# A change to a kernel

A Trainium2 kernel in raw Bass. Each change is traced through the code before it is run; then its result is given, and at the end why.

## The inputs

From the reference program:

~~~python
kernel_name = 'mk_decoder_preln_d1_seqx_r2_945b1c'
~~~

The reference program's inputs, by name, type and shape:

~~~text
x: float32 [4, 1024, 512]
ctx_1024: float32 [4, 64, 512]
mask_Bx1xSxS2_ik1: int32 [4, 1, 1024, 64]
L0_attn_W_qkv: float32 [512, 1536]
L0_attn_W_out: float32 [512, 512]
L0_attn_b_out: float32 [512]
L0_xattn_Wq: float32 [512, 512]
L0_xattn_bq: float32 [512]
L0_xattn_Wk: float32 [512, 512]
L0_xattn_bk: float32 [512]
L0_xattn_Wv: float32 [512, 512]
L0_xattn_bv: float32 [512]
L0_xattn_Wo: float32 [512, 512]
L0_ffn_w1: float32 [512, 2048]
L0_ffn_b1: float32 [2048]
L0_ffn_w2: float32 [2048, 512]
L0_ffn_b2: float32 [512]
~~~

## The kernel

This version passes the check below. Parts that the changes do not touch are left out, as marked.

~~~python
import concourse.bass as bass
from concourse import mybir
from contextlib import ExitStack
P = 128
BATCH, SEQ, E = 4, 1024, 512
EC = E // P
TILE = 512
NB = TILE // P
TILES = BATCH * SEQ // TILE
TILES_PER_BATCH = SEQ // TILE
KEYS = 64
HEADS, HEAD_DIM = 16, 32
PAIRS = HEADS // 2
# ... lines 14 to 18 left out
SELF_SCALE = float(E) ** -0.5
CROSS_SCALE = float(HEAD_DIM) ** -0.5
MASKED = -3.0e38
WARM_UP = 8
# ... lines 23 to 38 stand in the diff
FIRST_BANK = (0, 1, 5, 3)
def decoder_layer_program(nc, x, ctxT, mask, wqkvT, woutT, b_out, xwqT, bq, xwkT, bk, xwvT, bv, xwoT,
                          w1, b1, w2, b2, out):
    fp32, fp32r, i32 = mybir.dt.float32, mybir.dt.float32r, mybir.dt.int32
    ALU, ACT, AX = mybir.AluOpType, mybir.ActivationFunctionType, mybir.AxisListType
    def product(pe, out_ap, lhs, rhs, start, stop):
        pe.matmul(out_ap, lhs[1], rhs[0], start=start, stop=False)
        pe.matmul(out_ap, lhs[0], rhs[1], start=False, stop=False)
        return pe.matmul(out_ap, lhs[0], rhs[0], start=False, stop=stop)
    def f(ap):
        return ap.bitcast(fp32)
    def cols(n, width=P):
        return slice(n * width, (n + 1) * width)
# ... lines 52 to 57 left out
    with whole:
        def names(stack):
            def sb(name, shape, dt=fp32):
                return stack.enter_context(nc.sbuf_tensor(name, shape, dt))
            def pair(name, shape):
                return sb(name + "_hi", shape, fp32r), sb(name + "_lo", shape, fp32r)
            def sem(name):
                return stack.enter_context(nc.semaphore(name))
            return sb, pair, sem
        def at(hl, *index):
            return tuple(part[(slice(None),) + index] for part in hl)
        sb, pair, sem = names(whole)
        bank = [whole.enter_context(nc.psum_tensor(f"bank{i}", [P, TILE], fp32)) for i in range(8)]
        ident = sb("ident", [P, P])
        resid = sb("resid", [P, 2, NB, E])
        zn = sb("zn", [P, NB, E])
        zT_parts = sb("zT", [P, 2, EC, TILE], fp32r)
        zT = zT_parts[:, 0, :, :], zT_parts[:, 1, :, :]
        raws = sb("raws", [P, 2 * STAGES, E])
# ... lines 77 to 80 left out
        mv1, mv2, mv3 = sb("mv1", [P, NB, 2]), sb("mv2", [P, NB, 2]), sb("mv3", [P, NB, 2])
        ve1, ve2, ve3 = sb("ve1", [P, NB]), sb("ve2", [P, NB]), sb("ve3", [P, NB])
        rstd1, rstd2, rstd3 = sb("rstd1", [P, NB]), sb("rstd2", [P, NB]), sb("rstd3", [P, NB])
# ... lines 84 to 93 left out
        ln1, ln2, ln3 = (tuple(sem(f"{n}_{what}") for what in ("stats", "mv", "ve", "rstd", "ready"))
                         for n in ("ln1", "ln2", "ln3"))
        z1_ready, z2_ready, z3_ready = ln1[4], ln2[4], ln3[4]
        z1T_done, z1T_hi, z1T_lo = sem("z1T_done"), sem("z1T_hi"), sem("z1T_lo")
        z2T_done, z2T_hi, z2T_lo = sem("z2T_done"), sem("z2T_hi"), sem("z2T_lo")
# ... lines 99 to 101 left out
        proj_done, x2_ready = sem("proj_done"), sem("x2_ready")
        def chunks(ap):
            return ap.rearrange("p (c t) -> p c t", c=EC)
# ... lines 105 to 117 left out
        def norm_rows(dve, rows_of, mv, rstd, ln, t):
            dve.wait_ge(ln[3], t + 1)
            for i in range(NB):
                dve.tensor_scalar(zn[:, i, :], rows_of(i), mv[:, i, 0:1], rstd[:, i:i + 1],
                                  ALU.subtract, ALU.mult).then_inc(ln[4], 1)
        def transposed_rows(pe, ready, t, i, to_bank, done):
            pe.wait_ge(ready, NB * t + i + 1)
            for c in range(EC):
                last = pe.transpose(bank[to_bank][:, cols(c)], zn[:, i, cols(c)], ident[:, :])
            last.then_inc(done, 1)
        def transpose_high(act, i, from_bank, done, made, t):
            act.wait_ge(done, NB * t + i + 1)
            act.activation(zT[0][:, :, cols(i)], chunks(bank[from_bank][:, :]), ACT.Copy).then_inc(made, 1)
# ... lines 131 to 134 left out
        def transposed_chunks(pe, t, first_bank):
            pe.wait_ge(z1_ready, NB * (t + 1))
            for c in range(EC):
                for i in range(NB):
                    last = pe.transpose(bank[first_bank + c][:, cols(i)], zn[:, i, cols(c)], ident[:, :])
# ... lines 140 to 163 left out
        def second_residual(dve, b, i, slot, banks=PROJ_BANK):
            dve.wait_ge(proj_done, NB * b + i + 1)
            dve.tensor_tensor(resid[:, slot, i, :], bank[banks[i]][:, :], resid[:, slot, i, :], ALU.add
                              ).then_inc(x2_ready, 1)
        QUADS = P // SQUARE
# ... lines 169 to 175 left out
        with layer:
            sb, pair, sem = names(layer)
# ... lines 178 to 180 left out
            wqk = weight_views(0)
# ... lines 182 to 189 left out
            attn = pair("attn", [P, 4, TILE])
# ... lines 191 to 196 left out
            values_done, values_added = sem("values_done"), sem("values_added")
            bias_loaded = sem("bias_loaded")
            z1_cols = sb("z1_cols", [P, EC, TILE])
            values = [z1_cols[:, b, :] for b in range(BATCH)]
            ahead = [raws[:, i, :] for i in range(NB)]
            turned = raws[:, 0:NB, :].rearrange("p n e -> p (n e)").rearrange(
                "p (c q i t) -> p (c q) i t", c=EC, q=QUADS, i=NB)
# ... lines 204 to 209 stand in the diff
                return part_[:, c, :].rearrange("p (i r t) -> p i r t", r=QUADS, i=NB)
            RAWS = 2 * NB
            def raw(n):
# ... lines 213 to 218 left out
            def stats_ahead(dve, n, blocks):
                for i in blocks:
                    dve.wait_ge(ahead_loaded[i], 16 * n)
                dve.nop(nofuse=True)
                for i in blocks:
                    dve.bn_stats(stats1[:, i, :], ahead[i]).then_inc(ln1[0], 1)
            def aggregate(dve, n, mv, ln):
                dve.wait_ge(ln1[0], NB * (n + 1))
                dve.nop(nofuse=True)
                for i in range(NB):
                    dve.bn_aggr(mv[:, i, :], stats1[:, i, :]).then_inc(ln[1], 1)
# ... lines 230 to 236 left out
            with setup:
                sb, pair, sem = names(setup)
                PARTS = 8
# ... lines 240 to 257 left out
                with nc.Block() as block:
# ... lines 259 to 357 left out
                    def _(pe):
                        def fold(first_chunk, banks, done):
                            for c in range(EC):
# ... lines 361 to 366 left out
                                for m in range(EC):
                                    pe.matmul(bank[banks + m][:, :], part[1][:, n % PARTS, cols(m)],
                                              part[0][:, (n + 1) % PARTS, :], start=False, stop=False)
                                    last = pe.matmul(bank[banks + m][:, :], part[0][:, n % PARTS, cols(m)],
# ... lines 371 to 391 left out
                        for b in range(BATCH):
                            for c in range(EC // 2, EC):
                                last = value_share(b, c)
                            last.then_inc(values_done, 1)
            both = ExitStack()
# ... lines 397 to 410 stand in the diff
                mask_loaded, mask_ready = sem("mask_loaded"), sem("mask_ready")
                y_done, s1_done, v_done, pT_done, pv_done = (
                    sem("y_done"), sem("s1_done"), sem("v_done"), sem("pT_done"), sem("pv_done"))
                q_done, s2_done, o_done = sem("q_done"), sem("s2_done"), sem("o_done")
                y_hi, v_hi, pT_hi, q_hi, o_hi = sem("y_hi"), sem("v_hi"), sem("pT_hi"), sem("q_hi"), sem("o_hi")
                y_lo, v_lo, pT_lo, q_lo, o_lo = sem("y_lo"), sem("v_lo"), sem("pT_lo"), sem("q_lo"), sem("o_lo")
# ... lines 417 to 419 left out
                s2_masked, attn_full, attn_lo = sem("s2_masked"), sem("attn_full"), sem("attn_lo")
                keys_done, keys_out, keys_stored = sem("keys_done"), sem("keys_out"), sem("keys_stored")
                kv_loaded, kv_hi, kv_ready = sem("kv_loaded"), sem("kv_hi"), sem("kv_ready")
                x_biased, x1_ready = sem("x_biased"), sem("x1_ready")
# ... lines 424 to 443 left out
                def pipeline(engine, step, last_step, peeled=0):
                    step(0, None, 0)
                    step(1, 0, 1)
                    with engine.Fori(0, (TILES - 2 - peeled) // 2) as n:
                        for u in range(2):
                            step(2 * n + u + 2, 2 * n + u + 1, u)
                    for t in range(TILES - peeled, TILES):
                        step(t, t - 1, t % 2)
                    last_step(TILES - 1)
# ... lines 453 to 459 stand in the diff
                    return not (isinstance(a, int) and a >= TILES - 2)
                with nc.Block() as block:
                    @block.sync
                    def _(sp):
# ... lines 464 to 474 left out
                        for b in range(BATCH):
                            sp.wait_ge(values_added, b + 1)
                            sp.dma_start(values_dram[b, :, :], values[b]).then_inc(values_stored, 16)
                        sp.dma_start(b2_row[:, :], b2.partition_broadcast(P)).then_inc(b_loaded, 16)
                        def step(a, b, par):
                            if b is not None:
                                sp.wait_ge(kv_ready, len(BLOCKS) * (b + 1))
                                load_kv(b + 1)
                            if more(a):
# ... lines 484 to 499 stand in the diff
                            if b is not None:
                                sp.wait_ge(s2_masked, PAIRS * (b + 1))
                                load_mask(b + 1)
                            if b is None:
                                sp.wait_ge(keys_out, EC)
                                sp.dma_start(keys_dram.rearrange("b p n -> p b n"),
                                             keysT.rearrange("p b c k -> p b (c k)")).then_inc(keys_stored, 16)
                            if isinstance(a, int) and a == TILES - 1:
                                for i in range(NB):
                                    sp.wait_ge(x1_ready, NB * a + i + 1)
                                    sp.dma_start(x_in[:, i, :], x2_dram[i, :, :]).then_inc(x_loaded[i], 16)
                            else:
# ... lines 512 to 529 stand in the diff
                    @block.gpsimd
                    def _(pool):
                        def silu_low(b, j):
                            pool.wait_ge(attn_full, PAIRS * b + j + 1)
                            pool.tensor_tensor(attn[1][:, j % 4, :], act_in[:, j % 3, :], f(attn[0][:, j % 4, :]),
                                               ALU.subtract).then_inc(attn_lo, 1)
                        def step(a, b, par):
# ... lines 537 to 542 left out
                            else:
                                pool.wait_ge(z2_ready, NB * a)
# ... lines 545 to 559 left out
                        def last_step(b):
# ... lines 561 to 565 left out
                    def _(act):
                        def y_high(a, m):
                            act.wait_ge(y_done, EC * a + m + 1)
                            act.activation(yv[0][:, m, :], bank[y_bank(a, m)][:, :], ACT.Copy).then_inc(y_hi, 1)
# ... lines 570 to 580 left out
                        def keys_high(b):
                            act.wait_ge(kv_loaded, 32 * (b + 1))
                            for hi, source in SECOND + [(hi, source) for (hi, _), source in BLOCKS]:
                                act.activation(hi, source, ACT.Copy).then_inc(kv_hi, 1)
                        def q_high(b, m):
                            act.wait_ge(q_done, EC * b + m + 1)
# ... lines 587 to 589 left out
                        def z1_high_now(a):
                            act.wait_ge(z1_moved, MOVES * a)
                            act.wait_ge(v_done, NB * a)
                            for c in range(EC):
                                z1_high(c)
                        def z1_high(c):
                            act.activation(by_blocks(zT[0], c), by_quads(c), ACT.Copy).then_inc(z1T_hi, 1)
                        def step(a, b, par):
                            if b is not None:
# ... lines 599 to 616 stand in the diff
                            act.wait_ge(s1_bias, a + 1)
                            for i in range(NB):
                                act.activation(prob[:, i, :], prob[:, i, :], ACT.Exp, bias=nbias[:, i:i + 1],
# ... lines 620 to 631 left out
                            act.activation(probT[0][:, :], bank[PROB_BANK][:, :], ACT.Copy).then_inc(pT_hi, 1)
                            if b is not None:
# ... lines 634 to 636 left out
                                silu(b, 7)
                                o_high(b, 2)
# ... lines 639 to 662 stand in the diff
                                q_high(b, m)
                            silu(b, 0)
# ... lines 665 to 679 left out
                            w1_high(act, 0)
                            w1_high(act, 1)
                            o_high(b, 2, LAST_OUT_BANK)
                            o_high(b, 3, LAST_OUT_BANK)
                            transpose_high(act, 3, FIRST_BANK[3], z3T_done, z3T_hi, 0)
                        pipeline(act, step, last_step)
                    @block.vector
                    def _(dve):
                        def low(hl, m, from_bank, hi_made, made, value):
                            dve.wait_ge(hi_made, value)
                            dve.tensor_tensor(hl[1][:, m, :], bank[from_bank][:, :], f(hl[0][:, m, :]),
                                              ALU.subtract).then_inc(made, 1)
                        def v_low(a, i):
                            low(yv, i, VALUE_BANK[i], v_hi, v_lo, NB * a + i + 1)
                        def y_low(a, m):
                            low(yv, m, y_bank(a, m), y_hi, y_lo, EC * a + m + 1)
                        def add_values():
                            dve.wait_ge(bias_loaded, 64)
                            for b in range(BATCH):
                                dve.wait_ge(values_done, b + 1)
                                dve.tensor_tensor(values[b], bank[b][:, :], bv_row[:, :], ALU.add
                                                  ).then_inc(values_added, 1)
                        def o_low(b, m, banks=OUT_BANK):
                            low(qo, m, banks[m], o_hi, o_lo, EC * b + m + 1)
                        def q_low(b, m):
                            for n, r in enumerate(HALVES):
                                dve.wait_ge(q_hi, 2 * (EC * b + m) + n + 1)
                                dve.scalar_tensor_tensor(qo[n][HALVES[1 - n], m, :], bank[m][r, :],
                                                         bq_col[r, m:m + 1], f(qo[n][r, m, :]), ALU.add,
                                                         ALU.subtract).then_inc(q_lo, 1)
                        def mask_scores(b, j, banks=SCORE_BANK):
                            dve.wait_ge(s2_done, PAIRS * b + j + 1)
                            if j >= 3:
                                dve.wait_ge(attn_lo, PAIRS * b + j - 2)
                            dve.scalar_tensor_tensor(act_in[:, j % 3, :], bank[banks[j]][:, :], CROSS_SCALE,
                                                     mask_f[:, :], ALU.mult, ALU.mult).then_inc(s2_masked, 1)
                        def x1_rows(i, par):
                            return resid[:, par, i, :]
                        def start_step(b):
                            dve.wait_ge(kv_hi, len(SECOND + BLOCKS) * b + len(SECOND) + HEADS_PER_CHUNK)
                            for (hi, lo), source in BLOCKS[:HEADS_PER_CHUNK]:
                                dve.tensor_tensor(lo, source, f(hi), ALU.subtract).then_inc(kv_ready, 1)
                        def z1_low(a, c):
                            dve.wait_ge(z1T_hi, EC * a + c + 1)
# ... lines 724 to 734 stand in the diff
                                    dve.transpose(turned[:, :, i, :], zn[:, i, :].rearrange(
                                        "p (b f) -> p b f", f=SQUARE)).then_inc(z1_turned, 1)
# ... lines 737 to 740 left out
                        def values_low(b):
                            dve.wait_ge(kv_hi, len(SECOND + BLOCKS) * (b + 1))
                            for (hi, lo), source in BLOCKS[HEADS_PER_CHUNK:]:
                                dve.tensor_tensor(lo, source, f(hi), ALU.subtract).then_inc(kv_ready, 1)
                        def step(a, b, par):
                            if b is not None:
# ... lines 747 to 750 left out
                                if more(a) and not first(b):
                                    rows_ahead(a + 1, b)
                                q_low(b, 0)
                                q_low(b, 1)
                                if not first(b):
# ... lines 756 to 768 stand in the diff
                                if first(b):
                                    values_low(b)
                                turn(a, range(2))
                                mask_scores(b, 3)
                            else:
                                add_values()
# ... lines 775 to 794 stand in the diff
                                dve.tensor_tensor(prob[:, i, :], self_scores(i, 0), causal[:, :], ALU.add
                                                  ).then_inc(s1_large, 1)
                            for i in range(NB):
                                dve.wait_ge(s1_large, NB * a + i + 1)
                                dve.tensor_tensor(prob[:, i, :], self_scores(i, 1), prob[:, i, :], ALU.add
                                                  ).then_inc(s1_masked, 1)
                            dve.wait_ge(s1_masked, NB * (a + 1))
                            dve.reduce_max(nmax[:, :], prob[:, :, :], AX.X, negate=True).then_inc(s1_max, 1)
# ... lines 803 to 832 left out
                            for i in range(NB):
                                dve.wait_ge(pv_done, NB * a + i + 1)
                                if b is not None and not first(b):
# ... lines 836 to 844 stand in the diff
                                if b is not None and i in (1, 2):
                                    o_low(b, i + 1)
                                dve.bn_stats(stats[:, i, :], x1_rows(i, par)).then_inc(ln2[0], 1)
                            dve.wait_ge(ln2[0], NB * (a + 1))
# ... lines 849 to 886 stand in the diff
                            q_low(b, 1)
                            mask_now(b)
# ... lines 889 to 911 left out
                    def _(pe):
                        def project(to_bank, lhs, rhs, done):
                            for c in range(EC):
                                last = product(pe, bank[to_bank][:, :], lhs(c), rhs(c), c == 0, c == EC - 1)
                            last.then_inc(done, 1)
                        def y_rows(a, m):
                            project(y_bank(a, m), lambda c: at(wqk, c, cols(m)), lambda c: at(zT, c), y_done)
                        def value_rows(i):
                            project(VALUE_BANK[i], lambda c: at(zT, c, cols(i)), lambda c: at(wvo, c), v_done)
                        def cross_scores(m, banks=SCORE_BANK):
                            for n in range(2):
# ... lines 923 to 925 left out
                                pe.matmul(bank[banks[j]][:, :], kb_hi[:, j, :], qo[n][:, m, :],
                                          start=False, stop=True).then_inc(s2_done, 1)
                        def cross_output(b, m, banks=OUT_BANK):
                            pe.wait_ge(attn_lo, PAIRS * b + 2 * m + 2)
                            for n in range(2):
                                j = 2 * m + n
# ... lines 932 to 938 stand in the diff
                                last.then_inc(proj_done, 1)
# ... lines 940 to 984 stand in the diff
                                              zT_parts[:, :, c, cols(i)], start=c == 0, stop=False)
                                    last = pe.matmul(self_scores(i, 1), yv[1][:, c, cols(i)],
                                                     zT[0][:, c, cols(i)], start=False, stop=c == EC - 1)
                                if i % 2 == 1:
                                    last.then_inc(s1_done, 1)
                            if b is not None:
                                pe.wait_ge(s2_masked, PAIRS * b + 3)
                            value_rows(1)
                            if b is not None:
                                pe.wait_ge(kv_ready, len(BLOCKS) * (b + 1))
                                pe.wait_ge(s2_masked, PAIRS * b + 4)
# ... lines 996 to 1004 left out
                            for i in range(NB):
                                last = pe.transpose(bank[PROB_BANK][:, cols(i)], prob[:, i, :], ident[:, :])
                            last.then_inc(pT_done, 1)
                            if b is not None:
                                for i in (2, 3):
# ... lines 1010 to 1016 stand in the diff
                                pe.wait_ge(s2_masked, PAIRS * (b + 1))
                            for i in range(NB):
                                pe.wait_ge(v_lo, NB * a + max(i, 1) + 1)
                                product(pe, bank[BLOCK_BANK[i]][:, :], at(probT, cols(i)), at(yv, i), True, True
                                        ).then_inc(pv_done, 1)
                            if b is not None:
                                cross_output(b, 2)
# ... lines 1024 to 1034 stand in the diff
                                        last = product(pe, key_chunk(m), at(wk, c, cols(m)),
# ... lines 1036 to 1055 stand in the diff
                            pe.wait_ge(q_lo, 2 * (EC * b + 1))
                            cross_scores(0, LAST_SCORE_BANK)
                            queries(b, [3])
                            pe.wait_ge(x2_ready, NB * b)
                            pe.wait_ge(q_lo, 2 * (EC * b + 2))
# ... lines 1061 to 1063 left out
                            pe.wait_ge(q_lo, 2 * (EC * b + 3))
                            pe.wait_ge(s2_masked, PAIRS * b + 2)
# ... lines 1066 to 1068 left out
                            pe.wait_ge(q_lo, 2 * (EC * b + 4))
# ... lines 1070 to 1072 left out
                            pe.wait_ge(s2_masked, PAIRS * b + 6)
# ... lines 1074 to 1078 left out
                            pe.wait_ge(s2_masked, PAIRS * (b + 1))
                            pe.wait_ge(o_lo, EC * b + 2)
                            for i in range(NB):
                                output_share(i, 1, LAST_PROJ_BANK)
                            cross_output(b, 2, LAST_OUT_BANK)
                            cross_output(b, 3, LAST_OUT_BANK)
                            transposed_rows(pe, z3_ready, 0, 3, FIRST_BANK[3], z3T_done)
                            for c in (2, 3):
                                pe.wait_ge(o_lo, EC * b + c + 1)
                                for i in range(NB):
                                    output_share(i, c, LAST_PROJ_BANK)
                        pipeline(pe, step, last_step)
        feed = ExitStack()
        with feed:
            sb, pair, sem = names(feed)
            w2p = pair("w2p", [P, FC, E])
            hid = pair("hid", [P, 4, TILE])
            gelu_out = sb("gelu_out", [P, 2, TILE])
            z3_cols = sb("z3_cols", [P, EC, TILE])
# ... lines 1098 to 1113 left out
            with nc.Block() as block:
                @block.sync
                def _(sp):
                    def step(t, more, par):
# ... lines 1118 to 1146 left out
                def _(pool):
# ... lines 1148 to 1162 left out
                    def step(t, more, par):
# ... lines 1164 to 1298 left out
~~~

## The check

Each version is built for the chip and then run in the instruction-level simulator with its race detector on. The run must end, and the outputs must be finite and agree with the reference within bounds. A version can fail by a data race, a semaphore race, a deadlock, NaN or inf, wrong values, a read of memory that it has not written, or a refusal by the build. The simulator fills memory that was never written with NaN and refuses most reads of bytes that still belong to an earlier tile.

## Change 1, to the kernel above

~~~diff
--- before.py
+++ after.py
@@ -23,16 +23,17 @@
 STAGES = 3
 SQUARE = 32
 LINE = 128
-VALUE_BANK = (5, 6, 7, 0)
+VALUE_BANK = (0, 6, 7, 5)
 SELF_BANK = (4, 3)
-PROB_BANK = 5
+PROB_BANK = 0
 KEY_BANK = (7, 5)
 SCORE_BANK = (4, 5, 6, 7, 1, 2, 3, 4)
-OUT_BANK = (7, 0, 1, 5)
+OUT_BANK = (7, 5, 1, 0)
 BLOCK_BANK = (2, 3, 4, 6)
-FIRST_Z2_BANK = (4, 6, 7, 5)
-FIRST_Y_BANK = (4, 1, 2, 3)
-PROJ_BANK = (7, 0, 1, 5)
+Y_BANK = (2, 3, 4, 6)
+FIRST_Y_BANK = (4, 6, 5, 7)
+PROJ_BANK = (7, 5, 1, 0)
+END_PROJ_BANK = (7, 0, 1, 5)
 LAST_SCORE_BANK = (6, 7, 4, 5, 2, 6, 3, 4)
 LAST_OUT_BANK = (7, 6, 4, 6)
 LAST_PROJ_BANK = (0, 1, 2, 7)
@@ -204,6 +205,16 @@
             ahead_loaded, z1_turned = [sem(f"ahead_loaded{i}") for i in range(NB)], sem("z1_turned")
             z1_moved = sem("z1_moved")
             MOVES = 16 * QUADS * QUADS
+            z2_turned, z2_moved = sem("z2_turned"), sem("z2_moved")
+            def move_squares(engine, source, rows, moved):
+                for r in rows:
+                    for q in range(QUADS):
+                        engine.dma_start(
+                            z1_cols[cols(q, SQUARE), :, :].rearrange(
+                                "f c (r n) -> f c r n", r=QUADS)[:, :, r, :],
+                            source[cols(r, SQUARE), 0:NB, :].rearrange(
+                                "f c (q n) -> f c q n", q=QUADS)[:, :, q, :]
+                            ).then_inc(moved, 16)
             def by_quads(c):
                 return z1_cols[:, c, :].rearrange("p (r i t) -> p i r t", r=QUADS, i=NB)
             def by_blocks(part_, c):
@@ -397,14 +408,17 @@
             with both:
                 sb, pair, sem = names(both)
                 yv = pair("yv", [P, EC, TILE])
+                scratch = sb("scratch", [P, NB, E])
+                turned2 = scratch[:, :, :].rearrange("p n e -> p (n e)").rearrange(
+                    "p (c q i t) -> p (c q) i t", c=EC, q=QUADS, i=NB)
                 HALVES = cols(0, P // 2), cols(1, P // 2)
-                act_in = sb("act_in", [P, 3, TILE])
-                keysT = act_in[:, 0:2, :].rearrange("p s (b c k) -> p (s b) c k", b=BATCH // 2, c=EC)
+                act_in = scratch[:, 0:3, :]
+                keysT = raws[:, NB:NB + 2, :].rearrange("p s (b c k) -> p (s b) c k", b=BATCH // 2, c=EC)
                 mask_i = sb("mask_i", [P, TILE], i32)
                 mask_f = f(mask_i[:, :])
                 keys_now = sb("keys_now", [P, EC, KEYS])
                 values_now = sb("values_now", [P, E])
-                prob = sb("prob", [P, NB, P])
+                prob = scratch[:, 3, :].rearrange("p (i k) -> p i k", i=NB)
                 probT = pair("probT", [P, TILE])
                 nmax, nbias = sb("nmax", [P, NB]), sb("nbias", [P, NB])
                 sums, den, rden = sb("sums", [P, NB]), sb("den", [P, NB]), sb("rden", [P, NB])
@@ -453,7 +467,9 @@
                 def first(t):
                     return isinstance(t, int) and t == 0
                 def y_bank(a, m):
-                    return FIRST_Y_BANK[m] if first(a) else m
+                    return FIRST_Y_BANK[m] if first(a) else Y_BANK[m]
+                def proj_bank(a):
+                    return PROJ_BANK if more(a) else END_PROJ_BANK
                 def more(a):
                     return not (isinstance(a, int) and a == TILES - 1)
                 def twice_more(a):
@@ -484,16 +500,7 @@
                                 sp.wait_ge(z1_turned, NB * (a + 1))
                                 if first(a):
                                     sp.wait_ge(values_stored, 16 * BATCH)
-                                else:
-                                    sp.wait_ge(z1T_lo, EC * (a + 1))
-                                for r in range(QUADS):
-                                    for q in range(QUADS):
-                                        sp.dma_start(
-                                            z1_cols[cols(q, SQUARE), :, :].rearrange(
-                                                "f c (r n) -> f c r n", r=QUADS)[:, :, r, :],
-                                            raws[cols(r, SQUARE), 0:NB, :].rearrange(
-                                                "f c (q n) -> f c q n", q=QUADS)[:, :, q, :]
-                                            ).then_inc(z1_moved, 16)
+                                move_squares(sp, raws, range(QUADS), z1_moved)
                             if twice_more(a):
                                 sp.wait_ge(z1_moved, MOVES * (a + 1))
                                 load_ahead(sp, a + 2)
@@ -512,18 +519,22 @@
                                 for i in range(NB):
                                     sp.wait_ge(x1_ready, NB * a + i + 1)
                                     load_x(sp, a + 1, i)
-                            if b is not None:
-                                store_x2(b, 1 - par)
-                            else:
+                            if b is None:
                                 sp.wait_ge(keys_stored, 16)
                                 sp.wait_ge(values_stored, 16 * BATCH)
                                 load_kv(0)
+                            if more(a):
+                                sp.wait_ge(z2_turned, NB * (a + 1))
+                                move_squares(sp, scratch, range(QUADS // 2), z2_moved)
+                            if b is not None:
+                                store_x2(b, 1 - par)
                         def store_x2(b, slot):
                             for i in range(NB):
                                 sp.wait_ge(x2_ready, NB * b + i + 1)
                                 sp.dma_start(x2_dram[b * NB + i, :, :], resid[:, slot, i, :]
                                              ).then_inc(x2_stored[i], 16)
                         def last_step(b):
+                            sp.wait_ge(z2_moved, MOVES * (TILES - 1))
                             for c in range(STAGES):
                                 load_ff_weights(sp, c)
                         pipeline(sp, step, last_step, peeled=2)
@@ -599,18 +610,9 @@
                                 keys_high(b)
                                 for m in range(EC - 1):
                                     q_high(b, m)
-                                if not first(b):
-                                    act.wait_ge(z1_moved, MOVES * a)
-                                    act.wait_ge(q_done, EC * (b + 1))
-                                    z1_high(0)
                                 q_high(b, EC - 1)
-                                if not first(b):
-                                    for c in range(1, EC):
-                                        z1_high(c)
                                 for j in range(4):
                                     silu(b, j)
-                            if b is not None and first(b):
-                                y_high(a, EC - 1)
                             else:
                                 for m in range(EC):
                                     y_high(a, m)
@@ -639,24 +641,28 @@
                                 o_high(b, 3)
                             else:
                                 v_high(a, 3)
-                                z1_high_now(1)
+                                z1_high_now(a + 1)
                                 for m in range(EC):
                                     if m % 2 == 0:
                                         act.wait_ge(keys_done, m // 2 + 1)
                                     act.activation(keysT[:, :, m, :], key_chunk(m).rearrange(
                                         "p (b k) -> p b k", b=BATCH), ACT.Identity, bias=bk_col[:, m:m + 1]
                                         ).then_inc(keys_out, 1)
-                            if first(a):
-                                y_high(1, 0)
-                                y_high(1, 1)
+                            if more(a):
+                                if b is not None:
+                                    z1_high_now(a + 1)
+                                act.wait_ge(z2_turned, NB * (a + 1))
+                                move_squares(act, scratch, range(QUADS // 2, QUADS), z2_moved)
+                                y_high(a + 1, 0)
+                                y_high(a + 1, 1)
+                                act.wait_ge(z2_moved, MOVES * (a + 1))
+                                for c in range(EC):
+                                    act.activation(by_blocks(attn[0], c), by_quads(c), ACT.Copy).then_inc(z2T_hi, 1)
+                                y_high(a + 1, 2)
+                                y_high(a + 1, 3)
+                            else:
                                 for i in range(NB):
-                                    act.wait_ge(z2T_done, i + 1)
-                                    act.activation(attn[0][:, :, cols(i)], chunks(bank[FIRST_Z2_BANK[i]][:, :]),
-                                                   ACT.Copy).then_inc(z2T_hi, 1)
-                                y_high(1, 2)
-                            else:
-                                for i in range(NB):
-                                    transpose_high(act, i, BLOCK_BANK[i], z2T_done, z2T_hi, a)
+                                    transpose_high(act, i, BLOCK_BANK[i], z2T_done, z2T_hi, 0)
                         def last_step(b):
                             keys_high(b)
                             for m in range(3):
@@ -724,11 +730,21 @@
                             dve.tensor_tensor(by_blocks(zT[1], c), by_quads(c), f(by_blocks(zT[0], c)), ALU.subtract
                                               ).then_inc(z1T_lo, 1)
                         def rows_ahead(n, b):
-                            if b is not None:
-                                dve.wait_ge(z2T_done, NB * (b + 1))
                             norm_rows(dve, lambda i: ahead[i], mv1, rstd1, ln1, n)
                             dve.wait_ge(z1_ready, NB * (n + 1))
                             dve.nop(nofuse=True)
+                        def turn2(a, b):
+                            dve.wait_ge(z2_ready, NB * (a + 1))
+                            if b is not None:
+                                dve.wait_ge(attn_lo, PAIRS * (b + 1))
+                            dve.nop(nofuse=True)
+                            for i in range(NB):
+                                dve.transpose(turned2[:, :, i, :], zn[:, i, :].rearrange(
+                                    "p (b f) -> p b f", f=SQUARE)).then_inc(z2_turned, 1)
+                        def z2_low(a, c):
+                            dve.wait_ge(z2T_hi, EC * a + c + 1)
+                            dve.tensor_tensor(by_blocks(attn[1], c), by_quads(c), f(by_blocks(attn[0], c)), ALU.subtract
+                                              ).then_inc(z2T_lo, 1)
                         def turn(a, blocks):
                             if more(a):
                                 for i in blocks:
@@ -756,13 +772,8 @@
                                     mask_now(b)
                                 q_low(b, 2)
                                 if not first(b):
-                                    z1_low(a, 0)
+                                    values_low(b)
                                 q_low(b, EC - 1)
-                                if not first(b):
-                                    for c in range(1, EC):
-                                        z1_low(a, c)
-                                if not first(b):
-                                    values_low(b)
                                 dve.wait_ge(mask_ready, b + 1)
                                 for j in range(3):
                                     mask_scores(b, j)
@@ -775,20 +786,17 @@
                                 stats_ahead(dve, 1, range(NB))
                             if b is not None:
                                 turn(a, range(2, NB))
-                            if b is not None and first(b):
-                                y_low(a, EC - 1)
-                            else:
+                            if b is None:
                                 for m in range(EC):
                                     y_low(a, m)
-                                    if b is None:
-                                        if m == 0:
-                                            aggregate(dve, 1, mv1, ln1)
-                                        elif m == 1:
-                                            rows_ahead(1, None)
-                                        elif m == 2:
-                                            turn(a, range(3))
-                                        else:
-                                            turn(a, [3])
+                                    if m == 0:
+                                        aggregate(dve, 1, mv1, ln1)
+                                    elif m == 1:
+                                        rows_ahead(1, None)
+                                    elif m == 2:
+                                        turn(a, range(3))
+                                    else:
+                                        turn(a, [3])
                             for i in range(NB):
                                 if i % 2 == 0:
                                     dve.wait_ge(s1_done, 2 * a + i // 2 + 1)
@@ -836,9 +844,6 @@
                                     dve.wait_ge(x2_stored[i], 16 * b)
                                 dve.tensor_tensor(x1_rows(i, par), bank[BLOCK_BANK[i]][:, :], x_in[:, i, :],
                                                   ALU.add).then_inc(x1_ready, 1)
-                            if b is None:
-                                for c in range(EC):
-                                    z1_low(1, c)
                             dve.wait_ge(x1_ready, NB * (a + 1))
                             dve.nop(nofuse=True)
                             for i in range(NB):
@@ -849,38 +854,40 @@
                             dve.nop(nofuse=True)
                             for i in range(NB):
                                 dve.bn_aggr(mv2[:, i, :], stats[:, i, :]).then_inc(ln2[1], 1)
-                            if twice_more(a):
-                                stats_ahead(dve, a + 2, (0, 1))
-                            elif not more(a):
+                            if more(a):
+                                for c in range(EC):
+                                    z1_low(a + 1, c)
+                                norm_rows(dve, lambda i: x1_rows(i, par), mv2, rstd2, ln2, a)
+                                turn2(a, b)
+                                if b is not None:
+                                    for i in range(3):
+                                        second_residual(dve, b, i, 1 - par)
+                                if twice_more(a):
+                                    stats_ahead(dve, a + 2, (0, 1))
+                                if b is not None:
+                                    second_residual(dve, b, 3, 1 - par)
+                                y_low(a + 1, 0)
+                                if twice_more(a):
+                                    stats_ahead(dve, a + 2, (2, 3))
+                                    aggregate(dve, a + 2, mv1, ln1)
+                                y_low(a + 1, 1)
+                                for c in range(EC):
+                                    z2_low(a, c)
+                                y_low(a + 1, 2)
+                                y_low(a + 1, 3)
+                            else:
                                 next_stats(dve, TILES, (0, 1))
-                            norm_rows(dve, lambda i: x1_rows(i, par), mv2, rstd2, ln2, a)
-                            if b is not None:
-                                second_residual(dve, b, 0, 1 - par)
-                                second_residual(dve, b, 1, 1 - par)
-                            if b is not None:
-                                second_residual(dve, b, 2, 1 - par)
-                            if first(a):
-                                y_low(1, 0)
-                                y_low(1, 1)
-                                for i in range(NB):
-                                    dve.wait_ge(z2T_hi, i + 1)
-                                    dve.tensor_tensor(attn[1][:, :, cols(i)], chunks(bank[FIRST_Z2_BANK[i]][:, :]),
-                                                      f(attn[0][:, :, cols(i)]), ALU.subtract).then_inc(z2T_lo, 1)
-                                y_low(1, 2)
-                            else:
+                                norm_rows(dve, lambda i: x1_rows(i, par), mv2, rstd2, ln2, a)
+                                for i in range(3):
+                                    second_residual(dve, b, i, 1 - par, END_PROJ_BANK)
                                 for i in range(NB):
                                     transpose_low(dve, i, BLOCK_BANK[i], z2T_hi, z2T_lo, a)
-                            if twice_more(a):
-                                stats_ahead(dve, a + 2, (2, 3))
-                                aggregate(dve, a + 2, mv1, ln1)
-                            elif not more(a):
                                 next_stats(dve, TILES, (2, 3))
-                            if b is not None:
-                                second_residual(dve, b, 3, 1 - par)
+                                second_residual(dve, b, 3, 1 - par, END_PROJ_BANK)
                         def last_step(b):
                             aggregate(dve, TILES, mv3, ln3)
                             start_step(b)
-                            dve.wait_ge(z2T_done, NB * (b + 1))
+                            dve.wait_ge(z2T_done, NB)
                             norm_rows(dve, lambda i: x_in[:, i, :], mv3, rstd3, ln3, 0)
                             q_low(b, 0)
                             values_low(b)
@@ -932,7 +939,7 @@
                                 last = product(pe, bank[banks[m]][:, :], at(vb, j), at(attn, j % 4),
                                                n == 0, n == 1)
                             last.then_inc(o_done, 1)
-                        def output_share(i, c, banks=PROJ_BANK):
+                        def output_share(i, c, banks):
                             last = product(pe, bank[banks[i]][:, :], at(qo, c, cols(i)), at(wo, c),
                                            c == 0, c == EC - 1)
                             if c == EC - 1:
@@ -940,45 +947,36 @@
                         def queries(b, chunks_):
                             pe.wait_ge(z2T_lo, NB * (b + 1))
                             for m in chunks_:
-                                if m < 2 and not first(b):
-                                    pe.wait_ge(x2_ready, NB * b - 2 + m)
-                                if first(b):
-                                    pe.wait_ge(y_lo, EC + min(m, 2) + 1)
+                                if more(b):
+                                    pe.wait_ge(y_lo, EC * (b + 1) + (m if m >= 2 else 0))
+                                    if m < 2 and not first(b):
+                                        pe.wait_ge(x2_ready, NB * b - m)
                                     project(m, lambda c: at(wq, c, cols(m)), lambda c: at(attn, c), q_done)
                                 else:
+                                    if m < 2:
+                                        pe.wait_ge(x2_ready, NB * b - 2 + m)
                                     project(m, lambda c: at(wq, c, cols(m)), lambda c: at(zT, c), q_done)
                         def step(a, b, par):
                             if b is not None:
                                 queries(b, range(EC))
                                 if not first(b):
                                     pe.wait_ge(x2_ready, NB * b)
+                                pe.wait_ge(y_lo, EC * (a + 1))
                                 pe.wait_ge(kv_ready, len(BLOCKS) * b + HEADS_PER_CHUNK)
                                 for m in range(2):
                                     pe.wait_ge(q_lo, 2 * (EC * b + m + 1))
                                     cross_scores(m)
-                            if b is not None and first(b):
-                                pe.wait_ge(q_lo, 2 * EC * (b + 1))
-                                y_rows(a, EC - 1)
-                            elif b is None:
+                            if b is None:
                                 for m in range(EC):
-                                    if m > 0:
-                                        pe.wait_ge(values_added, m + 1)
                                     y_rows(a, m)
-                            else:
-                                for m, c in [(m, 0) for m in range(EC)] + [(m, c) for m in range(EC)
-                                                                           for c in range(1, EC)]:
-                                    if m == 0:
-                                        pe.wait_ge(z1T_lo, EC * a + c + 1)
-                                    if c == 0:
-                                        pe.wait_ge(q_lo, 2 * (EC * b + m + 1))
-                                    last = product(pe, bank[m][:, :], at(wqk, c, cols(m)), at(zT, c),
-                                                   c == 0, c == EC - 1)
-                                    if c == EC - 1:
-                                        last.then_inc(y_done, 1)
-                            if b is not None:
-                                pe.wait_ge(s2_masked, PAIRS * b + 2)
+                                pe.wait_ge(values_added, 1)
                             value_rows(0)
                             pe.wait_ge(y_lo, EC * (a + 1))
+                            if b is not None:
+                                pe.wait_ge(s2_masked, PAIRS * b + 1)
+                                pe.wait_ge(q_lo, 2 * EC * (b + 1))
+                            else:
+                                pe.wait_ge(values_added, EC)
                             for i in range(NB):
                                 for c in range(EC):
                                     pe.matmul(self_scores(i, slice(None)), yv[0][:, c, cols(i)],
@@ -1010,7 +1008,6 @@
                                     pe.wait_ge(o_lo, EC * b + i - 1)
                                     value_rows(i)
                             else:
-                                pe.wait_ge(values_added, 1)
                                 value_rows(3)
                             pe.wait_ge(pT_lo, a + 1)
                             if b is not None:
@@ -1024,11 +1021,11 @@
                                 cross_output(b, 3)
                                 if first(b):
                                     pe.wait_ge(wo_lo, EC)
-                                for i in range(3):
+                                for i in range(NB if more(a) else 3):
                                     for c in range(EC):
                                         if i == 0:
                                             pe.wait_ge(o_lo, EC * b + c + 1)
-                                        output_share(i, c)
+                                        output_share(i, c, proj_bank(a))
                             else:
                                 for m in range(EC):
                                     for c in range(EC):
@@ -1036,20 +1033,16 @@
                                                        at(ctx2, c, slice(None), 0), c == 0, c == EC - 1)
                                     if m % 2 == 1:
                                         last.then_inc(keys_done, 1)
-                            if first(a):
-                                pe.wait_ge(z1T_lo, 2 * EC)
-                                y_rows(1, 0)
-                                y_rows(1, 1)
-                                pe.wait_ge(keys_out, EC)
-                                for i in range(NB):
-                                    transposed_rows(pe, z2_ready, a, i, FIRST_Z2_BANK[i], z2T_done)
-                                y_rows(1, 2)
+                            if more(a):
+                                pe.wait_ge(x1_ready, NB * (a + 1))
+                                pe.wait_ge(z1T_lo, EC * (a + 2))
+                                for m in range(EC):
+                                    y_rows(a + 1, m)
                             else:
                                 for i in range(NB):
                                     transposed_rows(pe, z2_ready, a, i, BLOCK_BANK[i], z2T_done)
-                            if b is not None:
                                 for c in range(EC):
-                                    output_share(3, c)
+                                    output_share(3, c, END_PROJ_BANK)
                         def last_step(b):
                             queries(b, range(3))
                             pe.wait_ge(kv_ready, len(BLOCKS) * b + HEADS_PER_CHUNK)
~~~

### Trace

1. The diff in order.
   - The bank tables move: `VALUE_BANK` (0,6,7,5), `PROB_BANK` 0, `OUT_BANK`/`PROJ_BANK` (7,5,1,0), `Y_BANK` (2,3,4,6), `FIRST_Y_BANK` (4,6,5,7), `END_PROJ_BANK` (7,0,1,5).
   - `z2_turned`, `z2_moved` and `move_squares` are new.
   - `scratch` [P,4,512] now holds `act_in` (rows 0-2), `prob` (row 3) and `turned2`. `keysT` moves to `raws` rows 4-5.
   - SP: the `z1T_lo` wait goes. Half of the z2 moves and a last `z2_moved` wait come.
   - ACT: z1 highs, z2 highs and `y_high(a + 1, ..)` move to the end of step a; ACT issues the other half of the moves.
   - DVE: z1 lows, `turn2`, z2 lows and y lows move to the end of step a.
   - PE: z2 transposes remain only for the last tile. `y_rows(a + 1, m)` closes each step, and bank waits are rewritten.

2. Space and shapes. `act_in` took 3·2048 bytes and `prob` 2048; `scratch` takes 8192, so growth is zero. `keysT` needs 2·(2·4·64) = 1024 elements, which is two `raws` rows of 512. `prob` splits 512 into 4×128. All are fp32 views with the partition in dim 0.

3. Trips. TILES = 8 and `peeled=2`: steps 0, 1, the loop 2..5, then 6 and 7. `more` is true through 6, so y of tile 0 comes from step 0 and y of tiles 1..7 from steps 0..6. `y_hi`/`y_lo` therefore count 4 per tile. ACT's surviving `else:` now pairs with `if b is not None:`, so `y_high(a, m)` runs only in step 0, matching PE and DVE.

4. Does `z2_moved` add up? QUADS is 4, and each engine issues 2·4 DMAs of 16, or 128. Both give 256, and MOVES is 256. ACT waits 256·(a+1), the whole total issued so far. The next batch needs `z2_turned`, which DVE raises only after z2 lows that followed `z2T_hi`, after that wait. No partial count can satisfy it; the Trainium skill's DMA page warns that only a full count means landed data, and this is the full count.

5. Is `scratch` overwritten too early? `turn2` waits `z2_ready` and `attn_lo` at PAIRS·(b+1), so silu reads by ACT (through `attn_full`) and Pool are finished. `prob` was read by PE before `pT_done`, which precedes `pv_done`, already awaited by DVE. In the other direction, next-step `mask_scores` and prob writes follow `z2_low`, whose `z2T_hi` follows ACT's full `z2_moved`. Ordered.

6. `z1_cols` has two users now, and SP lost `sp.wait_ge(z1T_lo, EC * (a + 1))`. Can the z1 move of step a land on z2 data of a-1 still being read? Its `z1_turned` comes from DVE after `q_low(b, ..)`, which needs `q_hi`, then `q_done`, then PE's `z2T_lo` at NB·(b+1). All z2 lows are complete, and the highs before them. For a=0 the `values_stored` wait remains.

7. The opposite case is z2 moves over z1 data. ACT's own highs precede the moves, through the lows' `z1T_hi` waits and then `z2_turned`. The lows `z1_low(a + 1, c)` precede `norm_rows` and `turn2` on DVE, and `z2_turned` is raised by later DVE operations. The skill's PSUM page states that VectorE's queue is strict FIFO, and its VectorE page says that a next op waits for the pipe to empty except where it is not held. `turn2` also waits on `z2_ready` of four later operations, so the low reads are several operations behind. This rests on the engine's own order rather than on a wait for `z1T_lo`; it is the thinnest edge here.

8. `zT` reuse: `z1_high_now(a + 1)` waits `v_done` at 4·(a+1), after all self scores and values of tile a on PE. `yv`: `y_high(a + 1, 0)` waits `y_done`, behind the probability products on PE. `attn`: z2 highs follow `y_high(a + 1, 1)`, hence every `cross_output(b, ..)`. Next-step silu writes follow `q_high(b, EC - 1)`, hence all queries. Nothing left open in these three.

9. Banks at a query. Bank 0 is PROJ index 3: `NB * b - 0` is all four. Bank 1 is index 2: NB·b-1 is three. Banks 2 and 3 are Y indices 0 and 1: `y_lo` at EC·(b+1)+2 and +3. Scores 0-3 use banks 4,5,6,7: full `y_lo` frees 4 and 6, `x2_ready` NB·b frees 5 and 7. For b=0, banks 5 and 7 held key chunks and the `keys_out` wait on PE is gone; `y_lo` of 8 follows ACT's `y_high(1, ..)`, queued behind those key copies, so the copies are past.

10. Banks inside a step. Value 0 goes to bank 0, freed by `q_lo` of m=0. Self scores use 4 and 3: `s2_masked` +1 and all `q_lo`. Value 1 in bank 6 waits +3. Output 1 in bank 5 has `attn_lo` +4, which implies score 1 was read. Value 3 in bank 5 waits `o_lo` 4b+2, output 1. Bank 0 as PROB follows value 0 just as bank 5 did under both names before; its wait is in left-out lines 996-1004. Output 3 in bank 0 follows `pT_lo`. Output shares reach 5, 1, 0 after all `o_lo`. `y_rows` on 2,3,4,6 waits `x1_ready`, the BLOCK read. Step 0: y in 4,6,5,7 misses value banks 0-3; later users wait `values_added` 1 and EC.

11. Cycle at a step's end? PE's y needs z1 lows; those need ACT highs; those need `z1_moved`, issued by SP early in step a. `z2_turned` needs neither y nor projections. SP waits for it before `store_x2(b, ..)`, whose `x2_stored` is consumed only next step. In step 0 SP waits `keys_out` first; ACT reaches it without z2. Projections precede y on PE. No cycle.

12. Last tile: z2 goes through PE. `z2T_done` first counts here, so `transpose_high(.., 0)` and the wait for NB fit. `z2T_hi` runs from 28 to 32, and `z2T_lo` 32 meets the last queries. END banks 7,0,1,5 match `x2_ready` NB·b-2+m. SP's `z2_moved` wait at 7·256 also implies `z1_moved`, so the feed weights do not overwrite `raws` under a move.

13. `keysT` in `raws` rows 4-5: whether left-out loads (464-474) use those rows during step 0 cannot be read off. Printed code in this block touches only rows 0-3 until the last step, and the key store is awaited before then.

14. Weighing: no printed line leaves an access unordered or a count short. The riskiest access is the z2 move into `z1_cols` over `z1_low` reads, closed by DVE order before `z2_turned`; the unseen tenants of `raws` rows 4-5 come next. The forecast is that it passes.

Verdict before the run: it passes the check (chance of passing: 77 in 100).

### Result

The version failed with a data race.

~~~text
PsumBankConflict: PSUM bank conflict (core 0): DVE READ(bank0) and the earlier PE WRITE(bank0) both use PSUM bank 0, partitions 0-31, and nothing orders them: the earlier instruction is PE instruction #2315 and engine DVE is only synchronized with PE instructions through #2296.
Prior Instruction I-4413 :  PE Matmult out=[dt.float32@bank0_set:[[512, 128], [1, 512]]] in=[dt.float32r@w1_parts_set+13312:[[16384, 128], [1, 512]], dt.float32r@qo_lo_set+1408:[[2048, 128], [1, 128]]] start_tensor_calc=False stop_tensor_calc=False tile_size=(128, 128) tile_position=(0, 0) 
Current Instruction I-3071 : DVE TensorTensor wait:S[proj_done]>=26 out=[dt.float32@resid_set+512:[[4096, 128], [1, 512]]] in=[dt.float32@bank0_set:[[512, 128], [1, 512]], dt.float32@resid_set+512:[[4096, 128], [1, 512]]] op=AluOpType.add  update:S[x2_ready]++1
~~~

## Trying a fix

The DVE instruction waits `proj_done` >= 26 and reads bank 0 into resid offset 512: 4·6+1+1, so b=6, i=1, through `END_PROJ_BANK` in step 7. The PE write uses qo_lo offset 1408 = 2·512+384: c=2, block 3. Block 3 meets bank 0 only in `PROJ_BANK`, so PE took the `more(a)` branch. Its call `pipeline(pe, step, last_step)` leaves `peeled` at 0; the `Fori` covers steps 2 to 7, `a` is never an int there and `more(a)` stays true. The new `proj_bank(a)` and `if more(a)` lines on PE need step 7 peeled. The count 26 orders PE's block 1, not its block 3. ACT's call has the same slip, before `y_high(a + 1, ..)`. Both calls need `peeled=2`; changing only the banks would leave tile 8's projection.

~~~diff
--- before.py
+++ after.py
@@ -689,5 +689,5 @@
                             o_high(b, 3, LAST_OUT_BANK)
                             transpose_high(act, 3, FIRST_BANK[3], z3T_done, z3T_hi, 0)
-                        pipeline(act, step, last_step)
+                        pipeline(act, step, last_step, peeled=2)
                     @block.vector
                     def _(dve):
@@ -1081,5 +1081,5 @@
                                 for i in range(NB):
                                     output_share(i, c, LAST_PROJ_BANK)
-                        pipeline(pe, step, last_step)
+                        pipeline(pe, step, last_step, peeled=2)
         feed = ExitStack()
         with feed:
~~~

With steps 6 and 7 peeled, PE writes blocks 0 to 3 of b=6 to banks 7, 0, 1, 5, as DVE reads them, and transposes z2 for the last tile. `z2T_done` reaches 4, `z2T_hi` 32, and `y_done` stops at 32. The loop keeps two trips, an even split for `par`. New risks are left-out lines that test an int `a`, and faults in step 7 or the last step that the first failure hid. Waits traced there fit, so passing is likely. Chance of passing: 82 in 100.

The patched version passed the check.

The pass confirms that peeling tiles 6 and 7 on ACT and PE removes the conflict and that nothing behind it fails the check; the patched version was not run on a chip. The patch cures the fault: no wait is added, and no part of the change is given up. Neither hunk was tested alone. No other printed `pipeline` call needs mending; DVE's and Pool's are not printed. That DVE took the last-tile branch is read from the message: block 1 meets bank 0 only in `END_PROJ_BANK`.

## Why change 1 failed

`more(a)` in the kernel is false only for an int equal to `TILES - 1`, so a loop-built step always gets the "more" branch. Before the change the printed ACT and PE steps branched on `first(a)`, and one `PROJ_BANK` served all steps, so unpeeled loops agreed with DVE. A chip would be harmed: the Trainium skill's PSUM page says that such a collision raises an error and corrupts reads, and DVE would add the wrong bank anyway (not run).

The trace in hindsight. Step 3 went wrong: "TILES = 8 and `peeled=2`: steps 0, 1, the loop 2..5, then 6 and 7". That value stood on SP's call and was taken for every engine. The ACT and PE calls, printed in the kernel above, pass no `peeled`, so "`more` is true through 6" is false on those two engines. Setting them beside `isinstance(a, int)` in `more` would have shown tile 7 taking the other branch there.

Step 12 repeats the error: "z2 goes through PE" and "END banks 7,0,1,5 match" do not hold for PE's loop-built tile 7, and `z2T_done` never counts there. Step 1's "z2 transposes remain only for the last tile" falls too: with its unpeeled call, PE's step runs them for no tile.

Steps 4 and 11 also fail. At tile 7 ACT would wait `z1_moved` at 8·256 = 2048, while moves for tiles 1..7 give 1792. The `z2_moved` wait of step 4 would also be 2048, while SP issues its half only in steps 0..6. PE would wait `z1T_lo` at 36, while tile 0 and tiles 1..7 give 32 if, as is likely, the left-out setup supplies tile 0's four. So a hang likely stood behind the race; no run showed it, and the patched version removes it too. Step 14's "no printed line leaves an access unordered or a count short" falls with these steps.

To carry over. When a change adds a last-tile branch that tests for a Python int, check, for each engine whose step takes that branch, that its own `pipeline` call peels the last tile out of the loop. Check also that producer and consumer choose the same bank table for that tile, and that every count waited for there is still produced.
